# A change to a kernel

A Trainium2 kernel in Tile. Each change is traced through the code before it is run; then its result is given, and at the end why.

## The kernel

This version passes the check below.

~~~python
from contextlib import ExitStack
import concourse.bass as bass
import concourse.tile as tile
from concourse import mybir
from concourse.masks import make_identity
from concourse._compat import with_exitstack
F32 = mybir.dt.float32
I32 = mybir.dt.int32
AF = mybir.ActivationFunctionType
ALU = mybir.AluOpType
AX = mybir.AxisListType
P = 128
GROUPS = 32
EPS = 1e-5
HEADS0, D0 = 4, 64
HEADS1, D1 = 8, 32
TB = 512
HALF = P // 2
DEN_MAX = 1e25
DEN_MIN = 1e-20
class Later:
    def __init__(self):
        self.queue = []
    def after(self, steps, fn):
        self.queue.append([steps, fn])
    def tick(self):
        due = []
        for q in self.queue:
            q[0] -= 1
        due = [q for q in self.queue if q[0] <= 0]
        self.queue = [q for q in self.queue if q[0] > 0]
        for _, fn in due:
            fn()
    def flush(self):
        while self.queue:
            self.tick()
@with_exitstack
def kernel_body(
    ctx: ExitStack,
    tc: tile.TileContext,
    x: bass.AP,
    w_proj: bass.AP,
    b_proj: bass.AP,
    w_out: bass.AP,
    b_out: bass.AP,
    gn1_w: bass.AP,
    gn1_b: bass.AP,
    gn2_w: bass.AP,
    gn2_b: bass.AP,
    qkv_wT: bass.AP,
    proj_wT: bass.AP,
    proj_b: bass.AP,
    phys_bias: bass.AP,
    mlp_w1T: bass.AP,
    mlp_b1: bass.AP,
    mlp_w2T: bass.AP,
    mlp_b2: bass.AP,
    out: bass.AP,
):
    nc = tc.nc
    B, C, S = x.shape
    HID = mlp_w1T.shape[1]
    CC = C // P
    SB = S // P
    NT = S // TB
    HC = HID // P
    GSZ = C // GROUPS
    const = ctx.enter_context(tc.tile_pool(name="const", bufs=1))
    wp = const.tile([P, CC, 3, HEADS0, D0], F32, name="wp")
    for t in (1, 0, 2):
        for cc in range(CC):
            (nc.gpsimd if cc else nc.scalar).dma_start(
                wp[:, cc, t],
                w_proj[cc * P : (cc + 1) * P, :].rearrange(
                    "p (h t d) -> p t h d", t=3, d=D0
                )[:, t],
            )
    bp = b_proj.rearrange("(g i t d) -> i t d g", i=2, t=3, d=D0)
    bqk = const.tile([P, 3, HEADS0 // 2], F32, name="bqk")
    for i in range(2):
        for t in range(3):
            nc.gpsimd.dma_start(bqk[i * D0 : (i + 1) * D0, t, :], bp[i, t])
    pb = const.tile([P, HEADS1], F32, name="pb")
    nc.gpsimd.dma_start(pb, phys_bias.partition_broadcast(P))
    def load_vec(v, n, name):
        t = const.tile([P, n], F32, name=name)
        nc.gpsimd.dma_start(t, v.rearrange("(c p) -> p c", p=P))
        return t
    bo = load_vec(b_out, CC, "bo")
    g1w = load_vec(gn1_w, CC, "g1w")
    g1b = load_vec(gn1_b, CC, "g1b")
    g2w = load_vec(gn2_w, CC, "g2w")
    g2b = load_vec(gn2_b, CC, "g2b")
    pjb = load_vec(proj_b, CC, "pjb")
    m1b = load_vec(mlp_b1, HC, "m1b")
    m2b = load_vec(mlp_b2, CC, "m2b")
    def load_mat(w, name):
        k, n = w.shape
        t = const.tile([P, k // P, n], F32, name=name)
        nc.scalar.dma_start(t, w.rearrange("(c p) n -> p c n", p=P))
        return t
    wo = load_mat(w_out, "wo")
    wq = load_mat(qkv_wT, "wq")
    wpj = load_mat(proj_wT, "wpj")
    w1 = load_mat(mlp_w1T, "w1")
    w2 = load_mat(mlp_w2T, "w2")
    ident = const.tile([P, P], F32, name="ident")
    make_identity(nc, ident)
    gind = const.tile([P, P // GSZ], F32, name="gind")
    nc.vector.tensor_reduce(
        gind, ident.rearrange("p (g j) -> p g j", j=GSZ), AX.X, ALU.add
    )
    gavg = const.tile([P, P // GSZ, GSZ], F32, name="gavg")
    nc.vector.tensor_scalar(
        gavg,
        gind.unsqueeze(2).to_broadcast([P, P // GSZ, GSZ]),
        1.0 / GSZ,
        None,
        ALU.mult,
    )
    gavg = gavg.rearrange("p g j -> p (g j)")
    mhalf = const.tile([P, CC], F32, name="mhalf")
    nc.gpsimd.memset(mhalf, -0.5)
    ones = const.tile([P, D0], F32, name="ones")
    nc.gpsimd.memset(ones, 1.0)
    ebias = const.tile([P, HEADS1], F32, name="ebias")
    nc.scalar.activation(ebias, pb, AF.Exp)
    eones = const.tile([P, HEADS1, D1], F32, name="eones")
    nc.vector.tensor_copy(eones, ebias.unsqueeze(2).to_broadcast([P, HEADS1, D1]))
    bvo = const.tile([P, CC], F32, name="bvo")
    in_range = const.tile([P, 1], I32, name="in_range")
    with ExitStack() as first:
        first_pass(
            first, tc, x, out,
            dict(
                wp=wp, bqk=bqk, pb=pb, bo=bo, g1w=g1w, g1b=g1b, g2w=g2w,
                g2b=g2b, pjb=pjb, m1b=m1b, m2b=m2b, wo=wo, wq=wq, wpj=wpj, w1=w1,
                w2=w2, ident=ident, gavg=gavg, mhalf=mhalf, ones=ones, eones=eones,
                bvo=bvo,
                in_range=in_range,
            ),
        )
    good = nc.values_load(in_range[0:1, 0:1], min_val=0, max_val=1)
    with tc.If(good == 0):
        with ExitStack() as again:
            general_pass(
                again, tc, x, out,
                dict(
                    wp=wp, bqk=bqk, pb=pb, bo=bo, g1w=g1w, g1b=g1b, g2w=g2w,
                    g2b=g2b, pjb=pjb, m1b=m1b, m2b=m2b, wo=wo, wq=wq, wpj=wpj, w1=w1,
                    w2=w2, ident=ident, gavg=gavg, mhalf=mhalf, b_proj=b_proj,
                ),
            )
def first_pass(ctx, tc, x, out, k):
    nc = tc.nc
    B, C, S = x.shape
    CC, SB, NT = C // P, S // P, S // TB
    HC = k["w1"].shape[2] // P
    later = Later()
    act = ctx.enter_context(tc.tile_pool(name="act", bufs=1))
    work = ctx.enter_context(tc.tile_pool(name="work", bufs=2))
    small = ctx.enter_context(tc.tile_pool(name="small", bufs=2))
    ps_s = ctx.enter_context(
        tc.tile_pool(name="ps_s", bufs=3, space=bass.MemoryType.PSUM)
    )
    ps_a = ctx.enter_context(
        tc.tile_pool(name="ps_a", bufs=2, space=bass.MemoryType.PSUM)
    )
    def wide(name):
        return ps_s.tile([P, 2, TB], F32, tag="s", name=name)
    def bank(name):
        return ps_a.tile([P, TB], F32, tag="acc", name=name)
    blocks = 2 * B * NT * CC
    dsum = act.tile([P, blocks], F32, name="dsum")
    lsum = act.tile([P, blocks], F32, name="lsum")
    block = iter(range(blocks))
    def load_x(b):
        t = act.tile([P, CC, S], F32, tag="x", name=f"x_{b}", bufs=3)
        for cc in range(CC):
            nc.sync.dma_start(t[:, cc, :], x[b, cc * P : (cc + 1) * P, :])
        return t
    cols = [P]
    def product(o, w, r, **flags):
        for c0 in range(0, P, cols[0]):
            sl = slice(c0, c0 + cols[0])
            nc.tensor.matmul(o[sl], w[:, sl], r, **flags)
    def attention(layer, b, D, qT, kT, v_of, ones_of, scale, project):
        key = f"{layer}_{b}"
        G = P // D
        items = [(t, c) for t in range(NT) for c in range(CC)]
        if G > 2:
            items.sort(key=lambda tc: tc[1])
        units = [(i, kb) for i in range(len(items)) for kb in range(SB)]
        per = 6 // G
        steps = [units[n : n + per] for n in range(0, len(units), per)]
        res = []
        if G == 2:
            res.append(act.tile([P, CC, S], F32, tag="res", name=f"res_{key}"))
        accs, held, sums = {}, {}, {}
        def scores(i, kb):
            t, c = items[i]
            tiles = [wide(f"s_{key}_{i}_{kb}_{n}") for n in range(G // 2)]
            for g in range(G):
                for h in range(0, P, HALF):
                    nc.tensor.matmul(
                        tiles[g // 2][h : h + HALF, g % 2, :],
                        kT[g * D : (g + 1) * D, c, kb * P + h : kb * P + h + HALF],
                        qT[g * D : (g + 1) * D, c, t * TB : (t + 1) * TB],
                        start=True,
                        stop=True,
                    )
            es = []
            for n, s in enumerate(tiles):
                e = work.tile(
                    [P, 2, TB], F32, tag="e", name=f"e_{key}_{i}_{kb}_{n}", bufs=8
                )
                nc.scalar.activation(e, s, AF.Exp, scale=scale)
                es.append(e)
            return i, kb, es
        def weigh(i, kb, es):
            t, c = items[i]
            if kb == 0:
                accs[i] = bank(f"acc_{key}_{i}")
            for g in range(G):
                nc.tensor.matmul(
                    accs[i][g * D : (g + 1) * D, :],
                    v_of(c * G + g, kb),
                    es[g // 2][:, g % 2, :],
                    start=(kb == 0),
                    stop=(kb == SB - 1),
                )
            if kb == 0:
                held[i] = es
                return
            if kb == 1:
                sums[i] = [
                    work.tile([P, 2, TB], F32, tag="es", name=f"es_{key}_{i}_{n}", bufs=4)
                    for n in range(G // 2)
                ]
            for n, e in enumerate(es):
                d = sums[i][n]
                nc.vector.tensor_add(d, held[i][n] if kb == 1 else d, e)
            if kb == SB - 1:
                if not res:
                    res.append(act.tile([P, CC, S], F32, tag="res", name=f"res_{key}"))
                r = res[0][:, c, t * TB : (t + 1) * TB]
                nc.scalar.copy(r, accs.pop(i))
                later.after(2, lambda: normalise(i, r))
        def normalise(i, r):
            t, c = items[i]
            den = bank(f"den_{key}_{i}")
            for g in range(G):
                nc.tensor.matmul(
                    den[g * D : (g + 1) * D, :],
                    ones_of(c * G + g),
                    sums[i][g // 2][:, g % 2, :],
                    start=True,
                    stop=True,
                )
            at = next(block)
            d = work.tile([P, TB], F32, tag="d", name=f"d_{key}_{i}", bufs=1)
            nc.scalar.activation(
                d, den, AF.Identity, accum_out=dsum[:, at : at + 1]
            )
            nc.scalar.activation(
                den, den, AF.Exp, scale=-1.0 / DEN_MIN, accum_out=lsum[:, at : at + 1]
            )
            nc.vector.reciprocal(d, d)
            nc.vector.tensor_mul(r, r, d)
            if c == CC - 1:
                later.after(3, lambda: project(t, res[0]))
        cols[0] = D
        pending = []
        for step in steps:
            now = [scores(*u) for u in step]
            for p in pending:
                weigh(*p)
            pending = now
            yield
        for p in pending:
            weigh(*p)
        yield
        cols[0] = P
    def out_proj(key, w, nk, src, bias, xs, t, stats):
        ps = wide(f"{key}_{t}")
        for co in range(CC):
            for kc in range(nk):
                product(
                    ps[:, co, :],
                    w[:, kc, co * P : (co + 1) * P],
                    src(kc),
                    start=(kc == 0),
                    stop=(kc == nk - 1),
                )
        for co in range(CC):
            y = xs[:, co, t * TB : (t + 1) * TB]
            nc.vector.scalar_tensor_tensor(
                y, ps[:, co, :], bias[:, co : co + 1], y, ALU.add, ALU.add
            )
            if stats is not None:
                nc.vector.bn_stats(stats[:, co, t, :], y)
    def group_norm(key, src, stats, gw, gb, tag, out_tile, wait):
        st = {}
        def means():
            mv = small.tile([P, CC, 2], F32, tag="mv", name=f"mv_{key}")
            for cc in range(CC):
                nc.vector.bn_aggr(mv[:, cc, :], stats[:, cc].rearrange("p t k -> p (t k)"))
            mean_c = small.tile([P, CC], F32, tag="mean_c", name=f"mean_c_{key}")
            nc.vector.tensor_copy(mean_c, mv[:, :, 0])
            st.update(mv=mv, mean_c=mean_c)
            later.after(wait, variances)
        def variances():
            ps = bank(f"gm_{key}")
            product(ps[:, :CC], k["gavg"], st["mean_c"], start=True, stop=True)
            mean = small.tile([P, CC], F32, tag="mean", name=f"mean_{key}")
            nc.vector.tensor_copy(mean, ps[:, :CC])
            dv = small.tile([P, CC], F32, tag="dv", name=f"dv_{key}")
            nc.vector.tensor_sub(dv, st["mean_c"], mean)
            nc.vector.tensor_mul(dv, dv, dv)
            tv = small.tile([P, CC], F32, tag="tv", name=f"tv_{key}")
            nc.vector.tensor_add(tv, dv, st["mv"][:, :, 1])
            st.update(mean=mean, tv=tv)
            later.after(1, apply)
        def apply():
            ps = bank(f"gv_{key}")
            product(ps[:, :CC], k["gavg"], st["tv"], start=True, stop=True)
            rstd = small.tile([P, CC], F32, tag="rstd", name=f"rstd_{key}")
            nc.vector.tensor_scalar(rstd, ps[:, :CC], EPS, None, ALU.add)
            nc.gpsimd.tensor_tensor(rstd, rstd, k["mhalf"], ALU.pow)
            a = small.tile([P, CC], F32, tag="ga", name=f"ga_{key}")
            nc.vector.tensor_mul(a, rstd, gw)
            ma = small.tile([P, CC], F32, tag="gma", name=f"gma_{key}")
            nc.vector.tensor_mul(ma, st["mean"], a)
            c = small.tile([P, CC], F32, tag="gc", name=f"gc_{key}")
            nc.vector.tensor_sub(c, gb, ma)
            y = act.tile([P, CC, S], F32, tag=tag, name=f"gn_{key}")
            out_tile.append(y)
            for t in range(NT):
                sl = slice(t * TB, (t + 1) * TB)
                for cc in range(CC):
                    nc.vector.tensor_scalar(
                        y[:, cc, sl], src[:, cc, sl],
                        a[:, cc : cc + 1], c[:, cc : cc + 1], ALU.mult, ALU.add,
                    )
        means()
    def qkv(key, D, src, weights, b_qk, v_scale, qT, kT, v_dst):
        def qk(ch, which, t):
            ps = wide(f"qk_{key}_{ch}_{which}_{t}")[:, 0]
            for cc in range(CC):
                product(
                    ps,
                    weights(cc, which)[:, ch * P : (ch + 1) * P],
                    src[:, cc, t * TB : (t + 1) * TB],
                    start=(cc == 0),
                    stop=(cc == CC - 1),
                )
            d = (kT if which else qT)[:, ch, t * TB : (t + 1) * TB]
            if b_qk is None:
                nc.scalar.copy(d, ps)
            else:
                nc.scalar.activation(
                    d, ps, AF.Identity, bias=b_qk[:, which, ch : ch + 1]
                )
        def v(n):
            ps = wide(f"v_{key}_{n}")[:, 0]
            for i in range(2):
                sb = 2 * n + i
                for cc in range(CC):
                    product(
                        ps[:, i * C : (i + 1) * C],
                        src[:, cc, sb * P : (sb + 1) * P],
                        weights(cc, 2),
                        start=(cc == 0),
                        stop=(cc == CC - 1),
                    )
            d = v_dst[:, 2 * n : 2 * n + 2]
            ps = ps.rearrange("p (b h d) -> p b h d", b=2, d=D)
            if v_scale is None:
                nc.scalar.copy(d, ps)
            else:
                nc.vector.tensor_mul(
                    d, ps, v_scale.unsqueeze(1).to_broadcast([P, 2, C // D, D])
                )
        return (
            [
                lambda ch=ch, which=which, t=t: qk(ch, which, t)
                for ch in range(CC) for which in (1, 0) for t in range(NT)
            ],
            [lambda n=n: v(n) for n in range(SB // 2)],
        )
    def qkv_0(b, xb):
        q = act.tile([P, CC, S], F32, tag="q0", name=f"q0_{b}")
        kk = act.tile([P, CC, S], F32, tag="k0", name=f"k0_{b}")
        v = act.tile([P, SB, HEADS0, D0], F32, tag="v0", name=f"v0_{b}")
        return (q, kk, v), qkv(
            f"a{b}", D0, xb,
            lambda cc, which: k["wp"][:, cc, which].rearrange("p h d -> p (h d)"),
            k["bqk"], None, q, kk, v,
        )
    def qkv_1(b, xn):
        q = act.tile([P, CC, S], F32, tag="q1", name=f"q1_{b}")
        kk = act.tile([P, CC, S], F32, tag="k1", name=f"k1_{b}")
        v = act.tile([P, SB, HEADS1, D1], F32, tag="v1", name=f"v1_{b}")
        return (q, kk, v), qkv(
            f"b{b}", D1, xn,
            lambda cc, which: k["wq"][:, cc, which * C : (which + 1) * C],
            None, k["eones"], q, kk, v,
        )
    def attention_0(b, qkv_tiles, xb, norm):
        q, kk, v = qkv_tiles
        stats = small.tile([P, CC, NT, 6], F32, tag="st0", name=f"st0_{b}", bufs=2)
        def project(t, res):
            out_proj(
                f"o{b}", k["wo"], CC,
                lambda kc: res[:, kc, t * TB : (t + 1) * TB],
                k["bvo"], xb, t, stats,
            )
            if t == NT - 1:
                norm(stats)
        return attention(
            "a", b, D0, q, kk, lambda h, kb: v[:, kb, h], lambda h: k["ones"],
            float(D0) ** -0.5, project,
        )
    def attention_1(b, qkv_tiles, xb, norm):
        q, kk, v = qkv_tiles
        stats = small.tile([P, CC, NT, 6], F32, tag="st1", name=f"st1_{b}", bufs=2)
        def project(t, res):
            out_proj(
                f"j{b}", k["wpj"], CC,
                lambda kc: res[:, kc, t * TB : (t + 1) * TB],
                k["pjb"], xb, t, stats,
            )
            if t == NT - 1:
                norm(stats)
        return attention(
            "b", b, D1, q, kk, lambda h, kb: v[:, kb, h], lambda h: k["eones"][:, h],
            float(D1) ** -0.5, project,
        )
    def mlp(b, xb, hn):
        gs = {}
        def hidden(t, hp):
            ps = wide(f"m1_{b}_{t}_{hp}")
            for n in range(2):
                hc = 2 * hp + n
                for cc in range(CC):
                    nc.tensor.matmul(
                        ps[:, n, :],
                        k["w1"][:, cc, hc * P : (hc + 1) * P],
                        hn[0][:, cc, t * TB : (t + 1) * TB],
                        start=(cc == 0),
                        stop=(cc == CC - 1),
                    )
                g = work.tile([P, TB], F32, tag="g", name=f"g_{b}_{t}_{hc}", bufs=16)
                nc.scalar.activation(
                    g, ps[:, n, :], AF.Gelu, bias=k["m1b"][:, hc : hc + 1]
                )
                gs[t, hc] = g
        def reduce(t, co, half):
            n = TB // 2
            ps = wide(f"m2_{b}_{t}_{co}_{half}")[:, 0, :n]
            for hc in range(HC):
                product(
                    ps,
                    k["w2"][:, hc, co * P : (co + 1) * P],
                    gs[t, hc][:, half * n : (half + 1) * n],
                    start=(hc == 0),
                    stop=(hc == HC - 1),
                )
            y = xb[:, co, t * TB + half * n : t * TB + (half + 1) * n]
            nc.vector.scalar_tensor_tensor(
                y, ps, k["m2b"][:, co : co + 1], y, ALU.add, ALU.add
            )
            if half:
                nc.sync.dma_start(
                    out[b, co * P : (co + 1) * P, t * TB : (t + 1) * TB],
                    xb[:, co, t * TB : (t + 1) * TB],
                )
        return (
            [lambda t=t, hp=hp: hidden(t, hp) for t in range(NT) for hp in range(HC // 2)],
            [
                lambda t=t, co=co, half=half: reduce(t, co, half)
                for t in range(NT) for co in range(CC) for half in range(2)
            ],
        )
    def run(stage, fill=None):
        for n, _ in enumerate(stage):
            later.tick()
            if fill and n in fill:
                fill[n]()
    def run_pieces(pieces):
        for piece in pieces:
            piece()
            later.tick()
    xs = {0: load_x(0)}
    tiles0, (first_qk, first_v) = qkv_0(0, xs[0])
    run_pieces(first_qk + first_v)
    def fold_bias():
        ps = bank("bvo")
        for co in range(CC):
            for kc in range(CC):
                nc.tensor.matmul(
                    ps[:, co : co + 1],
                    k["wo"][:, kc, co * P : (co + 1) * P],
                    k["bqk"][:, 2, kc : kc + 1],
                    start=(kc == 0),
                    stop=(kc == CC - 1),
                )
        nc.vector.tensor_add(k["bvo"], ps[:, :CC], k["bo"])
    later.after(2, fold_bias)
    hidden, outputs = [], []
    last = NT * CC * SB - 1
    for b in range(B):
        if b + 1 < B:
            xs[b + 1] = load_x(b + 1)
        xn = []
        run(
            attention_0(
                b, tiles0, xs[b],
                lambda st, b=b, xn=xn: group_norm(
                    f"g{b}", xs[b], st, k["g1w"], k["g1b"], "res", xn, 1
                ),
            )
        )
        first = []
        if b + 1 < B:
            tiles0, (first_qk, first_v) = qkv_0(b + 1, xs[b + 1])
            first = first_qk + first_v
        run_pieces(first if b == 0 else hidden)
        later.flush()
        tiles1, (qk, v) = qkv_1(b, xn[0])
        n = len(qk) // CC
        run_pieces(qk[:n] + v)
        fill = dict(zip((0, 1, 2, 4), qk[n:]))
        rest = outputs + (first if b > 0 else [])
        end = []
        if b == B - 1:
            rest, end = rest[:4], rest[4:]
        for m, piece in enumerate(rest):
            fill[5 + m * (last - 5) // (len(rest) - 1)] = piece
        hn = []
        run(
            attention_1(
                b, tiles1, xs[b],
                lambda st, b=b, hn=hn: group_norm(
                    f"h{b}", xs[b], st, k["g2w"], k["g2b"], "gn", hn, 2
                ),
            ),
            fill,
        )
        run_pieces(end)
        hidden, outputs = mlp(b, xs[b], hn)
    later.flush()
    run_pieces(hidden + outputs)
    ok = small.tile([P, 2], F32, name="ok", bufs=1)
    for j, (what, most) in enumerate(((dsum, DEN_MAX), (lsum, 1e-6))):
        top = small.tile([P, 1], F32, tag="top", name=f"top_{j}")
        nc.vector.tensor_reduce(top, what, AX.X, ALU.add)
        nc.vector.tensor_scalar(ok[:, j : j + 1], top, most, None, ALU.is_le)
    both = small.tile([P, 1], F32, name="both", bufs=1)
    nc.vector.tensor_mul(both, ok[:, 0:1], ok[:, 1:2])
    row = bank("ok_row")
    nc.tensor.transpose(row[0:1, :P], both, k["ident"])
    least = small.tile([P, 1], F32, name="least", bufs=1)
    nc.vector.tensor_reduce(least[0:1], row[0:1, :P], AX.X, ALU.min)
    nc.vector.tensor_copy(k["in_range"][0:1], least[0:1])
def general_pass(ctx, tc, x, out, k):
    nc = tc.nc
    B, C, S = x.shape
    CC, SB, NT, QT = C // P, S // P, S // TB, TB // P
    HC = k["w1"].shape[2] // P
    act = ctx.enter_context(tc.tile_pool(name="g_act", bufs=1))
    work = ctx.enter_context(tc.tile_pool(name="g_work", bufs=2))
    small = ctx.enter_context(tc.tile_pool(name="g_small", bufs=2))
    ps_s = ctx.enter_context(
        tc.tile_pool(name="g_ps_s", bufs=2, space=bass.MemoryType.PSUM)
    )
    ps_m = ctx.enter_context(
        tc.tile_pool(name="g_ps_m", bufs=4, space=bass.MemoryType.PSUM)
    )
    bv = small.tile([P, HEADS0, D0], F32, name="bv", bufs=1)
    nc.gpsimd.dma_start(
        bv,
        k["b_proj"].rearrange("(h t d) -> t h d", t=3, d=D0)[2].partition_broadcast(P),
    )
    pbs = small.tile([P, HEADS1], F32, name="pbs", bufs=1)
    nc.vector.tensor_scalar(pbs, k["pb"], float(D1) ** 0.5, None, ALU.mult)
    def mm_tile(name):
        return ps_m.tile([P, TB], F32, tag="mm", name=name)
    def attention(key, H, D, qA, kA, vA, scale, bias, resT):
        nb = H // qA.shape[1]
        per = P // D
        for t in range(NT):
            tb = slice(t * TB, (t + 1) * TB)
            for h in range(H):
                lo, sl = (h % nb) * 64, h // nb
                nm = small.tile([P, QT], F32, tag="nm", name=f"nm_{key}_{t}_{h}")
                for j in range(QT):
                    qb = t * QT + j
                    s = ps_s.tile([P, NT, TB], F32, tag="s", name=f"m_{key}_{t}_{h}_{j}")
                    for u in range(NT):
                        nc.tensor.matmul(
                            s[:, u, :],
                            qA[lo : lo + D, sl, qb * P : (qb + 1) * P],
                            kA[lo : lo + D, sl, u * TB : (u + 1) * TB],
                            start=True,
                            stop=True,
                        )
                    nc.vector.tensor_reduce(
                        nm[:, j : j + 1], s, AX.XY, ALU.max, negate=True
                    )
                row = mm_tile(f"row_{key}_{t}_{h}")
                for j in range(QT):
                    nc.tensor.transpose(
                        row[0:1, j * P : (j + 1) * P], nm[:, j : j + 1], k["ident"]
                    )
                d = qA[lo + D : lo + D + 1, sl, tb]
                if bias is None:
                    nc.vector.tensor_copy(d, row[0:1, :])
                else:
                    nc.vector.tensor_scalar(
                        d, row[0:1, :], pbs[0:1, h : h + 1], None, ALU.subtract
                    )
                acc = mm_tile(f"acc_{key}_{t}_{h}")
                for kb in range(SB):
                    s = ps_s.tile([P, NT, TB], F32, tag="s", name=f"w_{key}_{t}_{h}_{kb}")
                    nc.tensor.matmul(
                        s[:, 0, :],
                        kA[lo : lo + D + 1, sl, kb * P : (kb + 1) * P],
                        qA[lo : lo + D + 1, sl, tb],
                        start=True,
                        stop=True,
                    )
                    e = work.tile([P, TB], F32, tag="e", name=f"e_{key}_{t}_{h}_{kb}")
                    nc.scalar.activation(
                        e, s[:, 0, :], AF.Exp, scale=scale,
                        bias=0.0 if bias is None else bias[:, h : h + 1],
                    )
                    nc.tensor.matmul(
                        acc[: 2 * D, :],
                        vA[:, kb, h].rearrange("p o d -> p (o d)"),
                        e,
                        start=(kb == 0),
                        stop=(kb == SB - 1),
                    )
                rden = work.tile([P, TB], F32, tag="rden", name=f"rden_{key}_{t}_{h}")
                nc.vector.reciprocal(rden[:D, :], acc[D : 2 * D, :])
                r0 = (h % per) * D
                nc.vector.tensor_mul(
                    resT[r0 : r0 + D, h // per, tb], acc[:D, :], rden[:D, :]
                )
    def out_proj(key, w, nk, src, bias, xs, t, stats):
        for co in range(CC):
            ps = mm_tile(f"{key}_{t}_{co}")
            for kc in range(nk):
                nc.tensor.matmul(
                    ps,
                    w[:, kc, co * P : (co + 1) * P],
                    src(kc),
                    start=(kc == 0),
                    stop=(kc == nk - 1),
                )
            y = xs[:, co, t * TB : (t + 1) * TB]
            nc.vector.scalar_tensor_tensor(
                y, ps, bias[:, co : co + 1], y, ALU.add, ALU.add
            )
            if stats is not None:
                nc.vector.bn_stats(stats[:, co, t, :], y)
    def group_norm(key, src, stats, gw, gb):
        def tiny(name):
            return small.tile([P, CC], F32, tag=name, name=f"{name}_{key}")
        mv = small.tile([P, CC, 2], F32, tag="mv", name=f"mv_{key}")
        for cc in range(CC):
            nc.vector.bn_aggr(mv[:, cc, :], stats[:, cc].rearrange("p t k -> p (t k)"))
        mean_c, mean, dv, sq, tv = (tiny(n) for n in ("mean_c", "mean", "dv", "sq", "tv"))
        ve, rstd, a, ma, c = (tiny(n) for n in ("ve", "rstd", "a", "ma", "c"))
        nc.vector.tensor_copy(mean_c, mv[:, :, 0])
        ps = mm_tile(f"gm_{key}")
        nc.tensor.matmul(ps[:, :CC], k["gavg"], mean_c, start=True, stop=True)
        nc.vector.tensor_copy(mean, ps[:, :CC])
        nc.vector.tensor_sub(dv, mean_c, mean)
        nc.vector.tensor_mul(sq, dv, dv)
        nc.vector.tensor_add(tv, sq, mv[:, :, 1])
        ps2 = mm_tile(f"gv_{key}")
        nc.tensor.matmul(ps2[:, :CC], k["gavg"], tv, start=True, stop=True)
        nc.vector.tensor_scalar(ve, ps2[:, :CC], EPS, None, ALU.add)
        nc.gpsimd.tensor_tensor(rstd, ve, k["mhalf"], ALU.pow)
        nc.vector.tensor_mul(a, rstd, gw)
        nc.vector.tensor_mul(ma, mean, a)
        nc.vector.tensor_sub(c, gb, ma)
        y = act.tile([P, CC, S], F32, tag="gn", name=f"gn_{key}")
        for cc in range(CC):
            nc.vector.tensor_scalar(
                y[:, cc, :], src[:, cc, :],
                a[:, cc : cc + 1], c[:, cc : cc + 1], ALU.mult, ALU.add,
            )
        return y
    def qkv(key, H, D, src, weights, b_qk, b_v):
        nb, per = (1, 2) if D == 64 else (2, 4)
        qA = act.tile([P, H // nb, S], F32, tag="qA", name=f"qA_{key}")
        kA = act.tile([P, H // nb, S], F32, tag="kA", name=f"kA_{key}")
        vA = act.tile([P, SB, H, 2, D], F32, tag="vA", name=f"vA_{key}")
        for i in range(nb):
            nc.gpsimd.memset(kA[i * 64 + D : i * 64 + D + 1], 1.0)
        nc.gpsimd.memset(vA[:, :, :, 1, :], 1.0)
        for ch in range(CC):
            for which, dst in ((0, qA), (1, kA)):
                for t in range(NT):
                    ps = mm_tile(f"qk_{key}_{ch}_{which}_{t}")
                    for cc in range(CC):
                        nc.tensor.matmul(
                            ps,
                            weights(cc, which)[:, ch * P : (ch + 1) * P],
                            src[:, cc, t * TB : (t + 1) * TB],
                            start=(cc == 0),
                            stop=(cc == CC - 1),
                        )
                    for i in range(per):
                        h = ch * per + i
                        lo = (h % nb) * 64
                        d = dst[lo : lo + D, h // nb, t * TB : (t + 1) * TB]
                        p = ps[i * D : (i + 1) * D, :]
                        if b_qk is None:
                            nc.vector.tensor_copy(d, p)
                        else:
                            bias = b_qk[i * D : (i + 1) * D, which, ch : ch + 1]
                            nc.vector.tensor_scalar(d, p, bias, None, ALU.add)
        for sb in range(SB):
            ps = mm_tile(f"v_{key}_{sb}")
            for cc in range(CC):
                nc.tensor.matmul(
                    ps[:, :C],
                    src[:, cc, sb * P : (sb + 1) * P],
                    weights(cc, 2),
                    start=(cc == 0),
                    stop=(cc == CC - 1),
                )
            psv = ps[:, :C].rearrange("p (h d) -> p h d", d=D)
            if b_v is None:
                nc.vector.tensor_copy(vA[:, sb, :, 0, :], psv)
            else:
                nc.vector.tensor_tensor(vA[:, sb, :, 0, :], psv, b_v, ALU.add)
        return qA, kA, vA
    with tc.For_i(0, B, 1) as b:
        xb = act.tile([P, CC, S], F32, tag="x", name="gx")
        nc.sync.dma_start(
            xb, x[bass.ds(b, 1)].rearrange("o (c p) s -> p (o c) s", p=P)
        )
        res = act.tile([P, CC, S], F32, tag="res", name="gres")
        st = small.tile([P, CC, NT, 6], F32, tag="st", name="gst0")
        attention(
            "ga", HEADS0, D0,
            *qkv(
                "ga", HEADS0, D0, xb,
                lambda cc, which: k["wp"][:, cc, which].rearrange("p h d -> p (h d)"),
                k["bqk"], bv,
            ),
            float(D0) ** -0.5, None, res,
        )
        for t in range(NT):
            out_proj(
                "go", k["wo"], CC, lambda kc: res[:, kc, t * TB : (t + 1) * TB],
                k["bo"], xb, t, st,
            )
        xn = group_norm("gg", xb, st, k["g1w"], k["g1b"])
        res1 = act.tile([P, CC, S], F32, tag="res", name="gres1")
        st1 = small.tile([P, CC, NT, 6], F32, tag="st", name="gst1")
        attention(
            "gb", HEADS1, D1,
            *qkv(
                "gb", HEADS1, D1, xn,
                lambda cc, which: k["wq"][:, cc, which * C : (which + 1) * C],
                None, None,
            ),
            float(D1) ** -0.5, k["pb"], res1,
        )
        for t in range(NT):
            out_proj(
                "gj", k["wpj"], CC, lambda kc: res1[:, kc, t * TB : (t + 1) * TB],
                k["pjb"], xb, t, st1,
            )
        hn = group_norm("gh", xb, st1, k["g2w"], k["g2b"])
        for t in range(NT):
            g = act.tile([P, HC, TB], F32, tag="g", name=f"gg_{t}")
            for hc in range(HC):
                ps = mm_tile(f"gm1_{t}_{hc}")
                for cc in range(CC):
                    nc.tensor.matmul(
                        ps,
                        k["w1"][:, cc, hc * P : (hc + 1) * P],
                        hn[:, cc, t * TB : (t + 1) * TB],
                        start=(cc == 0),
                        stop=(cc == CC - 1),
                    )
                nc.scalar.activation(
                    g[:, hc, :], ps, AF.Gelu, bias=k["m1b"][:, hc : hc + 1]
                )
            out_proj("gm2", k["w2"], HC, lambda kc: g[:, kc, :], k["m2b"], xb, t, None)
        nc.sync.dma_start(
            out[bass.ds(b, 1)].rearrange("o (c p) s -> p (o c) s", p=P), xb
        )
def kernel(**inputs):
    import numpy as _np
    import concourse.bacc as _bacc
    import concourse.tile as _tile
    from concourse import mybir as _mybir
    from concourse.bass_utils import run_bass_kernel_spmd as _run
    x = _np.asarray(inputs["x"])
    B, C, H, W = x.shape
    given = {"x": x.reshape(B, C, H * W)}
    for name in (
        "L0_conv_w_proj", "L0_conv_b_proj", "L0_conv_w_out", "L0_conv_b_out",
        "L1_conv_gn1_w", "L1_conv_gn1_b", "L1_conv_gn2_w", "L1_conv_gn2_b",
        "L1_conv_qkv_w", "L1_conv_proj_w", "L1_conv_proj_b", "L1_conv_phys_bias",
        "L1_conv_mlp_w1", "L1_conv_mlp_b1", "L1_conv_mlp_w2", "L1_conv_mlp_b2",
    ):
        a = _np.asarray(inputs[name])
        if name in ("L1_conv_qkv_w", "L1_conv_proj_w", "L1_conv_mlp_w1", "L1_conv_mlp_w2"):
            a = a.T
        elif name == "L1_conv_phys_bias":
            a = a.reshape(-1)
        given[name] = a
    nc = _bacc.Bacc("TRN2", target_bir_lowering=False, num_devices=1)
    arrays, args = {}, []
    for name, a in given.items():
        a = _np.ascontiguousarray(a)
        arrays[f"in_{name}_dram"] = a
        args.append(nc.dram_tensor(f"in_{name}_dram", a.shape, _mybir.dt.from_np(a.dtype), kind="ExternalInput").ap())
    args.append(nc.dram_tensor("out_0_dram", (B, C, H * W), F32, kind="ExternalOutput").ap())
    with _tile.TileContext(nc) as tc:
        kernel_body(tc, *args)
    r = _run(nc, [arrays], core_ids=[0])
    return r.results[0]["out_0_dram"].reshape(B, C, H, W)
~~~

## The check

Each version is built for the chip and then run in the instruction-level simulator with its race detector on. The run must end, and the outputs must be finite and agree with the reference within bounds. A version can fail by a data race, a semaphore race, a deadlock, NaN or inf, wrong values, a read of memory that it has not written, or a refusal by the build. The simulator fills memory that was never written with NaN and refuses most reads of bytes that still belong to an earlier tile. Tile gives a tile its slot at its first write; tiles of one tag take their slots in the order in which the code first writes them, while other ready work may be reordered; a deadlock over slots is found when the kernel is built. The race detector takes semaphore waits and drains, with what follows from them, as order. Queue order serves between TensorE's matmuls and transposes, except in the row-tile case below; on another engine it does not order a compute instruction's write after an earlier compute instruction's read, whatever the distance. It also counts as data races, when nothing orders them, two engines on one PSUM bank and 32-partition quadrant, reads included; two matmuls from different row tiles of one tiling mode into one bank and quadrant; and two Pool instructions in which different Q7 cores both read or both write the same 16 partitions, the cores being counted from each operand's start partition. A wait on an engine's compute instruction covers its earlier compute instructions. Most reads of SBUF or PSUM bytes last written under another tensor's name are refused, padding included.

## Change 1, to the kernel above

~~~diff
--- before.py
+++ after.py
@@ -161,16 +161,21 @@
     work = ctx.enter_context(tc.tile_pool(name="work", bufs=2))
     small = ctx.enter_context(tc.tile_pool(name="small", bufs=2))
     ps_s = ctx.enter_context(
-        tc.tile_pool(name="ps_s", bufs=3, space=bass.MemoryType.PSUM)
+        tc.tile_pool(name="ps_s", bufs=1, space=bass.MemoryType.PSUM)
     )
     ps_a = ctx.enter_context(
         tc.tile_pool(name="ps_a", bufs=2, space=bass.MemoryType.PSUM)
     )
-    def wide(name):
-        return ps_s.tile([P, 2, TB], F32, tag="s", name=name)
+    turn, kept = [0], set()
+    def wide(name, n=None):
+        while n is None:
+            if turn[0] not in kept:
+                n = turn[0]
+            turn[0] = (turn[0] + 1) % 3
+        return ps_s.tile([P, 2, TB], F32, tag=f"s{n}", name=name)
     def bank(name):
         return ps_a.tile([P, TB], F32, tag="acc", name=name)
-    blocks = 2 * B * NT * CC
+    blocks = B * NT * (CC + 1)
     dsum = act.tile([P, blocks], F32, name="dsum")
     lsum = act.tile([P, blocks], F32, name="lsum")
     block = iter(range(blocks))
@@ -184,18 +189,151 @@
         for c0 in range(0, P, cols[0]):
             sl = slice(c0, c0 + cols[0])
             nc.tensor.matmul(o[sl], w[:, sl], r, **flags)
-    def attention(layer, b, D, qT, kT, v_of, ones_of, scale, project):
-        key = f"{layer}_{b}"
+    def denominators(key, d, n, rows, out_to, waits, then, copy):
+        w = d.shape[1] * len(rows) // P
+        spread = work.tile([P, 2 * TB // D0], F32, tag="spread", name=f"sp_{key}", bufs=2)
+        spread = spread[:, :w]
+        rr = work.tile([4, TB], F32, tag="rr", name=f"rr_{key}", bufs=1)
+        full = work.tile([P, n, TB], F32, tag="full", name=f"rd_{key}", bufs=1)
+        at = next(block)
+        copy(at)
+        for p, lo, num, _ in rows:
+            nc.sync.dma_start(
+                spread[lo : lo + num], d[p : p + 1].rearrange("o (a b) -> o a b", b=w)
+            )
+        def invert():
+            nc.vector.reciprocal(spread, spread)
+            for *_, parts in rows:
+                for row, c0, lo, num in parts:
+                    nc.sync.dma_start(
+                        rr[row : row + 1, c0 : c0 + num * w].rearrange(
+                            "o (a b) -> o a b", b=w
+                        ),
+                        spread[lo : lo + num],
+                    )
+            for row, lo, num, c in out_to:
+                nc.sync.dma_start(
+                    full[lo : lo + num, c],
+                    rr[row : row + 1].unsqueeze(1).to_broadcast([1, num, TB]),
+                )
+            later.after(waits[1], lambda: then(full))
+        def low():
+            nc.scalar.activation(
+                d, d, AF.Exp, scale=-1.0 / DEN_MIN, accum_out=lsum[:, at : at + 1]
+            )
+        later.after(waits[0], invert)
+        later.after(waits[2], low)
+    def den_tile(key):
+        return work.tile([P, TB], F32, tag="d", name=f"d_{key}", bufs=1)
+    def attention_a(b, qT, kT, v, project):
+        key, D, lag = f"a_{b}", D0, 2
+        items = [(t, c) for t in range(NT) for c in range(CC)]
+        units = [(i, kb) for i in range(len(items)) for kb in range(SB)]
+        res = act.tile([P, CC, S], F32, tag="res", name=f"res_{key}")
+        accs, held, sums = {}, {}, {}
+        def scores(i, kb):
+            t, c = items[i]
+            s = wide(f"s_{key}_{i}_{kb}")
+            for g in range(2):
+                for h in range(0, P, HALF):
+                    nc.tensor.matmul(
+                        s[h : h + HALF, g, :],
+                        kT[g * D : (g + 1) * D, c, kb * P + h : kb * P + h + HALF],
+                        qT[g * D : (g + 1) * D, c, t * TB : (t + 1) * TB],
+                        start=True,
+                        stop=True,
+                    )
+            e = work.tile([P, 2, TB], F32, tag="e", name=f"e_{key}_{i}_{kb}", bufs=8)
+            nc.scalar.activation(e, s, AF.Exp, scale=float(D) ** -0.5)
+            return i, kb, e
+        def weigh(i, kb, e):
+            t, c = items[i]
+            if kb == 0:
+                if i % 2:
+                    kept.add(2)
+                    acc = wide(f"acc_{key}_{i}", 2)
+                    accs[i] = [acc[:, h, :] for h in range(2)]
+                else:
+                    accs[i] = [bank(f"acc_{key}_{i}_{h}") for h in range(2)]
+            for h in range(2):
+                for g in range(2):
+                    nc.tensor.matmul(
+                        accs[i][h][g * D : (g + 1) * D, :],
+                        v[h * HALF : (h + 1) * HALF, kb, c * 2 + g],
+                        e[h * HALF : (h + 1) * HALF, g, :],
+                        start=(kb == 0),
+                        stop=(kb == SB - 1),
+                    )
+            if kb == 0:
+                held[i] = e
+                return
+            if kb == 1:
+                sums[i] = work.tile([P, 2, TB], F32, tag="es", name=f"es_{key}_{i}", bufs=4)
+            nc.vector.tensor_add(sums[i], held[i] if kb == 1 else sums[i], e)
+            if kb == SB - 1:
+                r = res[:, c, t * TB : (t + 1) * TB]
+                one, two = accs.pop(i)
+                nc.scalar.copy(r, one)
+                nc.vector.tensor_add(r, r, two)
+                kept.discard(2)
+                if c == CC - 1:
+                    later.after(1, lambda: normalise(t))
+        def normalise(t):
+            half = TB // 2
+            den = wide(f"den_{key}_{t}")[:, 0, :]
+            for c in range(CC):
+                for g in range(2):
+                    for h in range(2):
+                        j = (2 * g + h) * 32
+                        nc.tensor.matmul(
+                            den[j : j + 32, c * half : (c + 1) * half],
+                            k["ones"][:, :32],
+                            sums[t * CC + c][:, g, h * half : (h + 1) * half],
+                            start=True,
+                            stop=True,
+                        )
+            d = den_tile(f"{key}_{t}")
+            denominators(
+                f"{key}_{t}", d, CC,
+                [
+                    (
+                        (2 * g + h) * 32, (2 * g + h) * 32, 32,
+                        [
+                            (g * CC + c, h * half, (2 * g + h) * 32 + c * 16, 16)
+                            for c in range(CC)
+                        ],
+                    )
+                    for g in range(2) for h in range(2)
+                ],
+                [(g * CC + c, g * D, D, c) for g in range(2) for c in range(CC)],
+                (2, 3, 5) if t < NT - 1 else (1, 1, 26),
+                lambda full: scale(t, full),
+                lambda at: nc.scalar.activation(
+                    d, den, AF.Identity, accum_out=dsum[:, at : at + 1]
+                ),
+            )
+        def scale(t, full):
+            r = res[:, :, t * TB : (t + 1) * TB]
+            nc.vector.tensor_mul(r, r, full)
+            later.after(1 if t < NT - 1 else 3, lambda: project(t, res))
+        cols[0] = 32
+        pending = []
+        for n, u in enumerate(units):
+            pending.append(scores(*u))
+            if n >= lag:
+                weigh(*pending.pop(0))
+            yield
+        for p in pending:
+            weigh(*p)
+            if p is pending[-1]:
+                cols[0] = P
+            yield
+    def attention_b(b, qT, kT, v, project):
+        key, D = f"b_{b}", D1
         G = P // D
-        items = [(t, c) for t in range(NT) for c in range(CC)]
-        if G > 2:
-            items.sort(key=lambda tc: tc[1])
+        items = [(t, c) for c in range(CC) for t in range(NT)]
         units = [(i, kb) for i in range(len(items)) for kb in range(SB)]
-        per = 6 // G
-        steps = [units[n : n + per] for n in range(0, len(units), per)]
         res = []
-        if G == 2:
-            res.append(act.tile([P, CC, S], F32, tag="res", name=f"res_{key}"))
         accs, held, sums = {}, {}, {}
         def scores(i, kb):
             t, c = items[i]
@@ -214,7 +352,7 @@
                 e = work.tile(
                     [P, 2, TB], F32, tag="e", name=f"e_{key}_{i}_{kb}_{n}", bufs=8
                 )
-                nc.scalar.activation(e, s, AF.Exp, scale=scale)
+                nc.scalar.activation(e, s, AF.Exp, scale=float(D) ** -0.5)
                 es.append(e)
             return i, kb, es
         def weigh(i, kb, es):
@@ -224,7 +362,7 @@
             for g in range(G):
                 nc.tensor.matmul(
                     accs[i][g * D : (g + 1) * D, :],
-                    v_of(c * G + g, kb),
+                    v[:, kb, c * G + g],
                     es[g // 2][:, g % 2, :],
                     start=(kb == 0),
                     stop=(kb == SB - 1),
@@ -245,40 +383,45 @@
                     res.append(act.tile([P, CC, S], F32, tag="res", name=f"res_{key}"))
                 r = res[0][:, c, t * TB : (t + 1) * TB]
                 nc.scalar.copy(r, accs.pop(i))
-                later.after(2, lambda: normalise(i, r))
-        def normalise(i, r):
+                last = i == len(items) - 1
+                later.after(1 if last else 2, lambda: normalise(i, r, last))
+        def normalise(i, r, last):
             t, c = items[i]
             den = bank(f"den_{key}_{i}")
             for g in range(G):
                 nc.tensor.matmul(
                     den[g * D : (g + 1) * D, :],
-                    ones_of(c * G + g),
+                    k["eones"][:, c * G + g],
                     sums[i][g // 2][:, g % 2, :],
                     start=True,
                     stop=True,
                 )
-            at = next(block)
-            d = work.tile([P, TB], F32, tag="d", name=f"d_{key}_{i}", bufs=1)
-            nc.scalar.activation(
-                d, den, AF.Identity, accum_out=dsum[:, at : at + 1]
-            )
-            nc.scalar.activation(
-                den, den, AF.Exp, scale=-1.0 / DEN_MIN, accum_out=lsum[:, at : at + 1]
-            )
-            nc.vector.reciprocal(d, d)
-            nc.vector.tensor_mul(r, r, d)
+            d = den_tile(f"{key}_{i}")
+            denominators(
+                f"{key}_{i}", d, 1,
+                [(g * D, g * D, D, [(g, 0, g * D, D)]) for g in range(G)],
+                [(g, g * D, D, 0) for g in range(G)],
+                ((3, 3, 7) if b + 1 < B else (1, 1, 5)) if last else (1, 2, 4),
+                lambda full: scale(i, r, last, full),
+                lambda at: nc.scalar.activation(
+                    d, den, AF.Identity, accum_out=dsum[:, at : at + 1]
+                ),
+            )
+        def scale(i, r, last, full):
+            t, c = items[i]
+            nc.vector.tensor_mul(r, r, full[:, 0])
             if c == CC - 1:
-                later.after(3, lambda: project(t, res[0]))
+                wait = (12 if b + 1 < B else 1) if last else 1
+                later.after(wait, lambda: project(t, res[0]))
         cols[0] = D
-        pending = []
-        for step in steps:
-            now = [scores(*u) for u in step]
-            for p in pending:
-                weigh(*p)
+        pending = None
+        for u in units:
+            now = scores(*u)
+            if pending:
+                weigh(*pending)
             pending = now
             yield
-        for p in pending:
-            weigh(*p)
+        weigh(*pending)
         yield
         cols[0] = P
     def out_proj(key, w, nk, src, bias, xs, t, stats):
@@ -301,6 +444,17 @@
                 nc.vector.bn_stats(stats[:, co, t, :], y)
     def group_norm(key, src, stats, gw, gb, tag, out_tile, wait):
         st = {}
+        def averages(name, src):
+            ps = wide(name)
+            if cols[0] == P:
+                product(ps[:, 0, :CC], k["gavg"], src, start=True, stop=True)
+                return [(slice(0, P), ps[:, 0, :CC])]
+            halves = [slice(h, h + HALF) for h in range(0, P, HALF)]
+            for n, sl in enumerate(halves):
+                nc.tensor.matmul(
+                    ps[sl, n, :CC], k["gavg"][sl, sl], src[sl], start=True, stop=True
+                )
+            return [(sl, ps[sl, n, :CC]) for n, sl in enumerate(halves)]
         def means():
             mv = small.tile([P, CC, 2], F32, tag="mv", name=f"mv_{key}")
             for cc in range(CC):
@@ -310,22 +464,20 @@
             st.update(mv=mv, mean_c=mean_c)
             later.after(wait, variances)
         def variances():
-            ps = bank(f"gm_{key}")
-            product(ps[:, :CC], k["gavg"], st["mean_c"], start=True, stop=True)
             mean = small.tile([P, CC], F32, tag="mean", name=f"mean_{key}")
-            nc.vector.tensor_copy(mean, ps[:, :CC])
+            for sl, ps in averages(f"gm_{key}", st["mean_c"]):
+                nc.vector.tensor_copy(mean[sl], ps)
             dv = small.tile([P, CC], F32, tag="dv", name=f"dv_{key}")
             nc.vector.tensor_sub(dv, st["mean_c"], mean)
             nc.vector.tensor_mul(dv, dv, dv)
             tv = small.tile([P, CC], F32, tag="tv", name=f"tv_{key}")
             nc.vector.tensor_add(tv, dv, st["mv"][:, :, 1])
             st.update(mean=mean, tv=tv)
-            later.after(1, apply)
+            later.after(1 if cols[0] == P else 2, apply)
         def apply():
-            ps = bank(f"gv_{key}")
-            product(ps[:, :CC], k["gavg"], st["tv"], start=True, stop=True)
             rstd = small.tile([P, CC], F32, tag="rstd", name=f"rstd_{key}")
-            nc.vector.tensor_scalar(rstd, ps[:, :CC], EPS, None, ALU.add)
+            for sl, ps in averages(f"gv_{key}", st["tv"]):
+                nc.vector.tensor_scalar(rstd[sl], ps, EPS, None, ALU.add)
             nc.gpsimd.tensor_tensor(rstd, rstd, k["mhalf"], ALU.pow)
             a = small.tile([P, CC], F32, tag="ga", name=f"ga_{key}")
             nc.vector.tensor_mul(a, rstd, gw)
@@ -417,10 +569,7 @@
             )
             if t == NT - 1:
                 norm(stats)
-        return attention(
-            "a", b, D0, q, kk, lambda h, kb: v[:, kb, h], lambda h: k["ones"],
-            float(D0) ** -0.5, project,
-        )
+        return attention_a(b, q, kk, v, project)
     def attention_1(b, qkv_tiles, xb, norm):
         q, kk, v = qkv_tiles
         stats = small.tile([P, CC, NT, 6], F32, tag="st1", name=f"st1_{b}", bufs=2)
@@ -432,10 +581,7 @@
             )
             if t == NT - 1:
                 norm(stats)
-        return attention(
-            "b", b, D1, q, kk, lambda h, kb: v[:, kb, h], lambda h: k["eones"][:, h],
-            float(D1) ** -0.5, project,
-        )
+        return attention_b(b, q, kk, v, project)
     def mlp(b, xb, hn):
         gs = {}
         def hidden(t, hp):
@@ -495,7 +641,7 @@
     tiles0, (first_qk, first_v) = qkv_0(0, xs[0])
     run_pieces(first_qk + first_v)
     def fold_bias():
-        ps = bank("bvo")
+        ps = wide("bvo")[:, 0, :]
         for co in range(CC):
             for kc in range(CC):
                 nc.tensor.matmul(
@@ -542,7 +688,8 @@
             attention_1(
                 b, tiles1, xs[b],
                 lambda st, b=b, hn=hn: group_norm(
-                    f"h{b}", xs[b], st, k["g2w"], k["g2b"], "gn", hn, 2
+                    f"h{b}", xs[b], st, k["g2w"], k["g2b"], "q1", hn,
+                    4 if b + 1 < B else 2,
                 ),
             ),
             fill,
~~~

### Trace

1. Hunks in order.
- `ps_s` goes to `bufs=1`, with tags `s0`, `s1`, `s2` (two banks each). `wide` rotates over them, skipping indices in `kept`. `blocks` becomes `B*NT*(CC+1)`.
- New `denominators`: tiles `spread` (2 bufs), `rr` (1), `full` (1), `d` (1), and SBUF-to-SBUF DMAs.
- `attention_a`: 64-row tiles in `weigh`, accumulators in two `acc` banks or in `s2`; `den` in a wide tile.
- `attention_b`: new delays; the last `project` waits 12 ticks.
- `averages`: wide tiles, row halves when `cols[0] != P`.
- `fold_bias` uses `wide`. The second norm's output takes tag `q1`, with wait 4.

2. Sizes. `general_pass` has `bufs=2` tiles of `[P, NT, TB]` plus four banks, so NT is at most 2. `x` as 4 heads of 64 gives C=256 and CC=2. With NT=2, SB=8; `g` with `bufs=16` for NT·HC fits HC=8. B is not printed. PSUM: 3·2+2 = 8 banks. SBUF: `gn` (8 KiB) goes; `full` 4 KiB, `rr` 2 KiB and small `spread` come. Space is fine.

3. Do different row tiles meet in a bank? In `weigh`, row half h writes `accs[i][h]`, and both forms put h in its own bank. `scores` puts g in bank g. `averages` puts half n in `ps[sl, n]`. Within one tile, PE never mixes row tiles in one bank and quadrant here. The Trainium skill warns about exactly that collision; it is closed.

4. Denominator mapping. For (g,h), `den[j:j+32]` with j=(2g+h)·32 holds column block c for positions h·256 onward. w=512·4/128=16, so 32 partitions of `spread` take one row; c owns 16 of them. `(g*CC+c, h*half, lo+c*16, 16)` moves 256 values to the right place in `rr`, and `full[g*D.., c]` broadcasts row g·CC+c. For `attention_b`, row g goes to `rr[g]`. All rows read are written first. `at` is used NT times in a and NT·CC times in b per batch, which matches `blocks`. Values close. Whether `dma_start` accepts `[32,16]` against `[1,32,16]` is not shown by the printed lines.

5. Can single-buffered `d`, `rr`, `full` be rewritten before their last reader is traced? In a, unit u is weighed at step u+2. Normalise(0) is at tick 17, invert 19, scale and `low` 22. Normalise(1) is at tick 33; its `low` at +26 is traced no later than `later.flush()`. In b, item 0 ends at step 8: normalise 9, invert 10, scale 12, low 13, next normalise 17. The last normalise is tick 32; for b+1<B, invert falls at tick 2 of the next a, scale at 5, low at 6. The next `d` comes at tick 17. Closed.

6. `hn` on tag `q1`: written at tick 23 of the next a, after all scores of b; read by `hidden` before `qkv_1` writes the next q1. Closed.

7. Tag `res`, one buffer. The last project of b now runs at scale+12, tick 17 of the next a, and reads `res[:, kc, ...]` of the old tile. The new `res` of a is first written by `nc.scalar.copy(r, one)` at step 9 (unit 7), earlier in code. Is that a deadlock already? Not alone: the copy waits for release, while the project matmuls may be scheduled ahead if they need nothing behind that copy. So the question is what project needs: a wide slot.

8. At step 10, `weigh(8)` adds 2 to `kept` and puts `acc_1` in `s2`. Its readers are `nc.scalar.copy(r, one)` and `tensor_add(r, r, two)` at step 17, both writing the new `res`. `kept.discard(2)` follows, still in step 17. Tick 17 then runs project (queued at tick 5) ahead of normalise. If the rotation gives project index 2, project waits for `acc_1`, which waits for the new `res`, which waits for project. The value of `turn` decides.

9. Count `turn`, batch 0. Initial pieces: 8+4=12, turn 0. Scores 0 to 10 plus `fold_bias`: 12, turn 0. Units 11 to 17 with 2 kept use 0,1,0,1,0,1,0, turn 1. `den` takes 1, turn 2. Scores 18 to 26 plus one project: 10, turn 0. Units 27 to 31 kept: turn 1. `den`: turn 2. With a following batch, 12 `first` pieces plus project, gm, gv: 15, turn 2. `qk[:4]+v`: 8, turn 1. Attention b: 64 scores, 4 fills, one project = 69, turn 1.

10. Batch 1. Scores 0 to 10: 11, turn 0. Seven kept calls end at slot 0, turn 1. At tick 17 project takes slot 1: no cycle, since slot 1's previous tile is a score tile read by an Exp whose `e` slot frees through weigh, not through `res`. `den` takes 2 and may wait: turn 0. Scores 18 to 26, gm at 21, gv and project at 23: 12, turn 0. Kept 5: turn 1. `den`: turn 2. `hidden` 8 plus project, gm, gv: 11, turn 1. `qkv_1` 8: turn 0. So B=2 survives this place.

11. Batch 1 when batch 2 exists. `rest` is 8 outputs plus 12 `first`, so attention b makes 64+4+20+1=89 calls, turn 2. Batch 2: scores 0 to 10, 11 calls, turn 1. Seven kept calls use 1,0,1,0,1,0,1, leaving turn 2. Index 2 was discarded in step 17, so project at tick 17 gets `s2`.

12. Cycle: project's first matmul needs `s2` from `acc_1` of a_2; `acc_1` is released only after the copy and add into `res_a_2`; that tile needs the single `res` slot from `res_b_1`; that is released only after project's matmuls read it. Nothing else can break it.

13. Is B at least 3? B is not printed. The `x` tile has `bufs=3`, and `outputs + (first if b > 0 else [])` has a nonempty second part only for B of 3 or more. That favours B≥3 without proving it.

14. Weighing: no bank conflict, mapping fault or uninitialised read was found. The one fault is the slot cycle at batch 2, certain on any schedule for B≥3, met at build. For B=2 a pass would be likely. The forecast is a deadlock over the `res` and `s2` slots.

Verdict before the run: it deadlocks (chance of passing: 23 in 100).

### Result

The version deadlocked.

~~~text
DeadlockException: Deadlock detected!
Tile x_4_5517 (needed by I-5518, InstDMACopy from kernel.py::185) is waiting for a slot of tag 'x' of pool 'act' (bufs=3); all of that tag's slots are held by x_1_198, x_2_1635, x_3_3576.
Tile res_a_2_3580 (needed by I-3704, InstTensorCopy from kernel.py::276) is waiting for a slot of tag 'res' of pool 'act' (bufs=1); all of that tag's slots are held by res_b_1_2667.
Tile j1_1_3805 (needed by I-3806, InstMatmult from kernel.py::191) is waiting for a slot of tag 's2' of pool 'ps_s' (bufs=1); all of that tag's slots are held by acc_a_2_1_3713.
Tile acc_a_2_2_0_3856 (needed by I-3858, InstMatmult from kernel.py::260) is waiting for a slot of tag 'acc' of pool 'ps_a' (bufs=2); all of that tag's slots are held by acc_a_2_0_0_3602, acc_a_2_0_1_3603.
Tile s_a_2_2_6_3923 (needed by I-3924, InstMatmult from kernel.py::239) is waiting for a slot of tag 's0' of pool 'ps_s' (bufs=1); all of that tag's slots are held by s_a_2_2_4_3888.
Tile s_a_2_2_7_3937 (needed by I-3938, InstMatmult from kernel.py::239) is waiting for a slot of tag 's1' of pool 'ps_s' (bufs=1); all of that tag's slots are held by s_a_2_2_5_3900.
If the tiles on a line above must be live at the same time, raise bufs= for their tag or give some of them another tag.
  line 976, in kernel: with _tile.TileContext(nc) as tc:
~~~

## Trying a fix

Step 12 found this cycle. In the message, `j1_1` wants `s2`, held by `acc_a_2_1`; that accumulator's copy and add wait for `res_a_2`, whose slot `res_b_1` holds until `j1_1`'s matmuls read it. The `x`, `acc`, `s0` and `s1` lines queue behind it.

~~~diff
--- before.py
+++ after.py
@@ -412,5 +412,5 @@
             nc.vector.tensor_mul(r, r, full[:, 0])
             if c == CC - 1:
-                wait = (12 if b + 1 < B else 1) if last else 1
+                wait = (3 if b + 1 < B else 1) if last else 1
                 later.after(wait, lambda: project(t, res[0]))
         cols[0] = D
~~~

Scale stays at tick 5, so the last project moves to tick 8, before step 9 first writes the new `res` and step 10 keeps `s2`. The second norm follows at ticks 12 and 14; its `wide` calls skip the kept index, and `hn` still finds `q1` free. Every tag's previous tile then has its last access earlier in the code. No space is added. The remaining risk is a race or value fault that the deadlock hid. Chance of passing: 85 in 100.

The patched version passed the check.

The run confirms that the slot ring is gone and that no race or wrong value was hidden behind it; the patched version was not run on a chip. The patch cures the fault. It gives up nine ticks of the projection's delay, and the second norm's calls move earlier with it. The same line covers every batch but the last; at batch 1's tick 17, trace step 10 shows only the rotation keeping the projection off `s2`.

## Why change 1 failed

The rule, from the code and message: a `bufs=1` slot frees only after all accessors of its tile. A reader placed in the code after the next tile's first write is therefore safe only if nothing it needs waits for that write. In the kernel before change 1 `res` was single too, but accumulators came from `ps_a`, so no projection's `ps_s` slot waited on `res`.

On a chip. The build stops while the instructions are being ordered, so no program exists and nothing reaches a chip.

The trace in hindsight. Steps 8 to 12 decided it, and they hold: the rotation recounts to index 2 at tick 17 of batch 2.

Step 13 left B open; `x_4_5517` shows at least five batches, so the condition B≥3 held. Step 2 inferred NT=2 from a bound and HC=8 from `bufs=16`; tile names agree with the NT value, while HC is still inferred. Step 4 left the DMA shape form open; the build and the run of the patched version accepted it. Steps 3 and 4 (banks, mapping) could not be tested by the failing version, which stopped in the build; the pass of the patched version agrees with them, and with step 5 (single buffers). The order in step 6 also holds there, with `hn` written at tick 14 in place of 23.

To carry over. When a change lets an accumulator borrow a rotating PSUM slot and delays a reader of a single-buffered tile, count the rotation through several batches and check whether the delayed reader's slot is held by a tile whose release needs that same single buffer.
